# A change to a kernel

A Trainium2 kernel in Tile. Each change is traced through the code before it is run; then its result is given, and at the end why.

## The inputs

The reference program's inputs, by name, type and shape:

~~~text
x: float32 [4, 1024, 512]
cond_1024: float32 [4, 512]
mask_BxS_bf1: bool [4, 1024]
L0_cond_torus_dist: float32 [1, 1024, 1024]
L0_cond_ln1_g: float32 [512]
L0_cond_ln1_b: float32 [512]
L0_cond_Wqkv: float32 [512, 1536]
L0_cond_Wout: float32 [512, 512]
L0_cond_torus_scale: float32 [16]
L0_cond_ln2_g: float32 [512]
L0_cond_ln2_b: float32 [512]
L0_cond_W1: float32 [512, 2048]
L0_cond_b1: float32 [2048]
L0_cond_W2: float32 [2048, 512]
L0_cond_b2: float32 [512]
L0_cond_Wt: float32 [512, 1024]
L0_cond_bt: float32 [1024]
L1_cond_g1: float32 [512]
L1_cond_w_ada1: float32 [1024, 512]
L1_cond_b_ada1: float32 [1024]
L1_cond_w_qkv: float32 [1536, 512]
L1_cond_b_qkv: float32 [1536]
L1_cond_w_proj: float32 [512, 512]
L1_cond_b_proj: float32 [512]
L1_cond_g2: float32 [512]
L1_cond_w_ada2: float32 [1024, 512]
L1_cond_b_ada2: float32 [1024]
L1_cond_w_fc1: float32 [2048, 512]
L1_cond_b_fc1: float32 [2048]
L1_cond_w_fc2: float32 [512, 2048]
L1_cond_b_fc2: float32 [512]
~~~

## The kernel

This version passes the check below.

~~~python
from contextlib import ExitStack
import concourse.bass as bass
import concourse.tile as tile
from concourse import mybir
from concourse._compat import with_exitstack
from concourse.masks import make_identity
F32 = mybir.dt.float32
BF16 = mybir.dt.bfloat16
U8 = mybir.dt.uint8
AF = mybir.ActivationFunctionType
ALU = mybir.AluOpType
AX = mybir.AxisListType
PSUM = bass.MemoryType.PSUM
DRAM = bass.MemoryType.DRAM
P = 128
B, L, D, H, F = 4, 1024, 512, 16, 2048
HD = D // H
KT = D // P
FT = F // P
LT = L // P
NT = B * LT
NHG = D // P
HPG = H // NHG
QC = 256
NQ = QC // P
EPS = 1e-5
RMS_EPS = 1e-6
BIG = 1e30
MAGIC = 12582912.0
SCALE = float(HD) ** -0.5
@with_exitstack
def two_blocks(ctx: ExitStack, tc: tile.TileContext, a: dict, out: bass.AP):
    nc = tc.nc
    const = ctx.enter_context(tc.tile_pool(name="const", bufs=1))
    dram = ctx.enter_context(tc.tile_pool(name="dram", bufs=1, space=DRAM))
    def column(name, n):
        t = const.tile([P, n], F32, name=f"col_{name}")
        nc.scalar.dma_start(t, a[name].rearrange("(t p) -> p t", p=P))
        return t
    def row(pool, name, parts=P):
        v = a[name]
        t = pool.tile([parts, v.shape[0]], F32, name=f"row_{name}")
        nc.scalar.dma_start(t, v.partition_broadcast(parts))
        return t
    ident = const.tile([P, P], F32, name="ident")
    make_identity(nc, ident)
    identb = const.tile([P, P], BF16, name="identb")
    nc.vector.tensor_copy(identb, ident)
    ones = const.tile([P, P], F32, name="ones")
    nc.gpsimd.memset(ones, 1.0)
    eps_ln = const.tile([P, 1], F32, name="eps_ln")
    nc.gpsimd.memset(eps_ln, EPS)
    eps_rms = const.tile([P, 1], F32, name="eps_rms")
    nc.gpsimd.memset(eps_rms, RMS_EPS)
    g1c, b1c = column("L0_cond_ln1_g", KT), column("L0_cond_ln1_b", KT)
    g2c, b2c = column("L0_cond_ln2_g", KT), column("L0_cond_ln2_b", KT)
    btc = column("L0_cond_bt", 2 * KT)
    bf1c = column("L0_cond_b1", FT)
    tscale = row(const, "L0_cond_torus_scale")
    mod_a = const.tile([P, KT, B], F32, name="mod_a")
    mod_b = const.tile([P, KT, B], F32, name="mod_b")
    ada_rows = {
        n: [dram.tile([2, D], F32, name=f"ada{n}_{b}") for b in range(B)] for n in (1, 2)
    }
    x1 = [dram.tile([P, D], F32, name=f"x1_{t}") for t in range(NT)]
    def copy(i, o, x):
        if i % 2:
            nc.vector.tensor_copy(o, x)
        else:
            nc.scalar.copy(o, x)
    def norm_stats(small, xs):
        n = len(xs)
        mv = small.tile([P, n, 2], F32, name="mv")
        for i, x in enumerate(xs):
            st = small.tile([P, 6], F32, name="bnst")
            nc.vector.bn_stats(st, x)
            nc.vector.bn_aggr(mv[:, i, :], st)
        rstd = small.tile([P, n], F32, name="rstd")
        nc.scalar.activation(rstd, mv[:, :, 1], AF.Sqrt, bias=eps_ln)
        nc.vector.reciprocal(rstd, rstd)
        return mv, rstd
    def rms_stats(small, junk, xs):
        n = len(xs)
        rstd = small.tile([P, n], F32, name="rms")
        for i, x in enumerate(xs):
            sq = junk.tile([P, D], F32, name="sq")
            nc.scalar.activation(sq, x, AF.Square, accum_out=rstd[:, i : i + 1])
        nc.scalar.activation(rstd, rstd, AF.Sqrt, bias=eps_rms, scale=1.0 / D)
        nc.vector.reciprocal(rstd, rstd)
        return rstd
    def quantise(small, src, dst, wmean):
        n = src.shape[0]
        am = small.tile([n, 1], F32, name="am")
        nc.vector.tensor_reduce(am, src, AX.X, ALU.max, apply_absolute_value=True)
        nc.vector.tensor_scalar_max(am, am, EPS)
        s = small.tile([n, 1], F32, name="qs")
        nc.vector.reciprocal(s, am)
        nc.vector.tensor_scalar_mul(s, s, 127.0)
        nc.vector.tensor_scalar(src, src, s, MAGIC, ALU.mult, ALU.add)
        nc.gpsimd.tensor_scalar(dst, src, 1.0, -MAGIC, ALU.mult, ALU.add)
        deq = small.tile([n, 1], F32, name="deq")
        nc.vector.tensor_scalar(deq, am, wmean[:n], 1.0 / 127.0, ALU.mult, ALU.mult)
        return deq
    def ternary(stage, small, psum, name, dsts):
        src = a[name].rearrange("(t p) n -> p t n", p=P)
        kt, n = src.shape[1], src.shape[2]
        w = stage.tile([P, kt, n], F32, name="wstage", tag="wstage")
        part = small.tile([P, kt], F32, name=f"part_{name}")
        for t in range(kt):
            nc.sync.dma_start(w[:, t, :], src[:, t, :])
        for t in range(kt):
            nc.vector.tensor_reduce(
                part[:, t : t + 1], w[:, t, :], AX.X, ALU.add, apply_absolute_value=True
            )
        tot = psum.tile([P, kt], F32, name="mm", tag="mm")
        nc.tensor.matmul(tot, lhsT=ones, rhs=part, start=True, stop=True)
        mean = const.tile([P, 1], F32, name=f"mean_{name}")
        nc.vector.tensor_reduce(mean, tot, AX.X, ALU.add)
        nc.vector.tensor_scalar(mean, mean, 1.0 / (kt * P * n), EPS, ALU.mult, ALU.max)
        s = small.tile([P, 1], F32, name=f"ws_{name}")
        nc.vector.reciprocal(s, mean)
        for t in range(kt):
            nc.vector.tensor_scalar(w[:, t, :], w[:, t, :], s, 1.0, ALU.mult, ALU.min)
            nc.vector.tensor_scalar(w[:, t, :], w[:, t, :], -1.0, MAGIC, ALU.max, ALU.add)
            if t % 2:
                nc.gpsimd.tensor_scalar(dsts[t], w[:, t, :], 1.0, -MAGIC, ALU.mult, ALU.add)
            else:
                nc.scalar.activation(dsts[t], w[:, t, :], AF.Copy, bias=-MAGIC)
        return mean
    def attention(pools, b, qkv, softmax, o_tiles):
        small, pts, ots, ps_s, ps_mm, ps_acc = pools
        steps = [
            (hg, qc, j, qi)
            for hg in range(NHG)
            for qc in range(L // QC)
            for j in range(HPG)
            for qi in range(NQ)
        ]
        heads, sums, pt, acc, exps = {}, {}, {}, {}, {}
        def first(step):
            hg, qc, j, qi = step
            if hg not in heads:
                heads[hg] = qkv(hg)
            qT, kT, _ = heads[hg]
            if j == 0 and qi == 0:
                sums[hg, qc] = small.tile([P, NQ, HPG], F32, name="sums")
            rows = slice(j * HD, (j + 1) * HD)
            qt = qc * NQ + qi
            s = ps_s.tile([P, L], F32, name="scores", tag="s")
            for c in range(L // 512):
                nc.tensor.matmul(
                    s[:, bass.ts(c, 512)],
                    lhsT=qT[rows, bass.ts(qt, P)],
                    rhs=kT[rows, bass.ts(c, 512)],
                    start=True,
                    stop=True,
                )
            exps[step] = softmax(s, hg * HPG + j, qt, sums[hg, qc][:, qi, j : j + 1])
        def second(step):
            hg, qc, j, qi = step
            e = exps.pop(step)
            if qi == 0:
                pt[hg, qc, j] = pts.tile([P, LT, QC], F32, name="pt")
            p_t = pt[hg, qc, j]
            for half in range(2):
                tr = ps_mm.tile([P, LT // 2, P], F32, name="tr", tag="mm")
                for k in range(LT // 2):
                    nc.tensor.transpose(
                        tr[:, k, :], e[:, bass.ts(half * (LT // 2) + k, P)], ident
                    )
                nc.vector.tensor_scalar_max(
                    p_t[:, bass.ts(half, LT // 2), bass.ts(qi, P)], tr, 0.0
                )
            if qi < NQ - 1:
                return
            if j == 0:
                acc[hg, qc] = ps_acc.tile([P, QC], F32, name="acc", tag="acc")
            v = heads[hg][2]
            for k in range(LT):
                nc.tensor.matmul(
                    acc[hg, qc][j * HD : (j + 1) * HD, :],
                    lhsT=v[:, k, j * HD : (j + 1) * HD],
                    rhs=p_t[:, k, :],
                    start=(k == 0),
                    stop=(k == LT - 1),
                )
            del pt[hg, qc, j]
            if j < HPG - 1:
                return
            o_t = ots.tile([P, QC], F32, name="o_t")
            nc.scalar.copy(o_t, acc.pop((hg, qc)))
            r = sums.pop((hg, qc))
            nc.vector.reciprocal(r, r)
            nc.vector.tensor_scalar_max(r, r, 0.0)
            tr = ps_mm.tile([P, NQ, P], F32, name="tr_o", tag="mm")
            for q in range(NQ):
                nc.tensor.transpose(tr[:, q, :], o_t[:, bass.ts(q, P)], ident)
            for q in range(NQ):
                nc.vector.tensor_tensor(
                    o_tiles[qc * NQ + q][:, bass.ts(hg, P)].rearrange(
                        "p (j d) -> p j d", j=HPG
                    ),
                    tr[:, q, :].rearrange("p (j d) -> p j d", j=HPG),
                    r[:, q, :].unsqueeze(2).to_broadcast([P, HPG, HD]),
                    ALU.mult,
                )
        lag = 2
        for i in range(len(steps) + lag):
            if i < len(steps):
                first(steps[i])
            if i >= lag:
                second(steps[i - lag])
    with ExitStack() as st:
        wp = st.enter_context(tc.tile_pool(name="l0w", bufs=1))
        wqkv = wp.tile([P, KT, 3 * D], F32, name="wqkv")
        wout = wp.tile([P, KT, D], F32, name="wout")
        dist = wp.tile([P, LT, L], F32, name="dist")
        maskb = wp.tile([P, L], F32, name="maskb")
        xp = st.enter_context(tc.tile_pool(name="l0x", bufs=LT))
        def load_x(b):
            xs = []
            for t in range(LT):
                x = xp.tile([P, D], F32, name="x_in")
                nc.sync.dma_start(x, a["x"][b, bass.ts(t, P), :])
                xs.append(x)
            return xs
        with tc.tile_pool(name="ada", bufs=1) as ap, tc.tile_pool(
            name="ada_st", bufs=2
        ) as stage, tc.tile_pool(name="ada_ps", bufs=2, space=PSUM) as ps:
            gT = ap.tile([P, KT, B], F32, name="gT")
            nc.sync.dma_start(gT, a["condT"].rearrange("(t p) b -> p t b", p=P))
            c = ap.tile([B, D], F32, name="cond")
            nc.sync.dma_start(c, a["cond_1024"])
            wt = ap.tile([P, KT, 2 * D], F32, name="wt")
            nc.sync.dma_start(wt, a["L0_cond_Wt"].rearrange("(t p) n -> p t n", p=P))
            xs = load_x(0)
            nc.scalar.activation(gT, gT, AF.Gelu_apprx_tanh)
            tp_ps = ps.tile([P, 2 * KT, B], F32, name="tp_ps", tag="mm")
            for m in range(2 * KT):
                for k in range(KT):
                    nc.tensor.matmul(
                        tp_ps[:, m, :],
                        lhsT=wt[:, k, bass.ts(m, P)],
                        rhs=gT[:, k, :],
                        start=(k == 0),
                        stop=(k == KT - 1),
                    )
            tp = ap.tile([P, 2 * KT, B], F32, name="tp")
            nc.vector.tensor_tensor(
                tp, tp_ps, btc.unsqueeze(2).to_broadcast([P, 2 * KT, B]), ALU.add
            )
            for o, v in ((mod_a, g1c), (mod_b, b1c)):
                nc.vector.scalar_tensor_tensor(
                    o, tp[:, :KT, :], 1.0, v.unsqueeze(2).to_broadcast([P, KT, B]),
                    ALU.add, ALU.mult,
                )
            nc.vector.tensor_tensor(mod_b, mod_b, tp[:, KT:, :], ALU.add)
            cq = ap.tile([B, D], BF16, name="cq")
            one = ap.tile([P, 1], F32, name="one")
            nc.gpsimd.memset(one, 1.0)
            c_deq = quantise(ap, c, cq, one)
            cqT_ps = ps.tile([P, KT, B], BF16, name="cqT_ps", tag="mm")
            for k in range(KT):
                nc.tensor.transpose(cqT_ps[:, k, :], cq[:, bass.ts(k, P)], identb[:B, :B])
            cqT = ap.tile([P, KT, B], BF16, name="cqT")
            nc.vector.tensor_copy(cqT, cqT_ps)
            for n in (1, 2):
                wb = ap.tile([P, KT, 2 * D], BF16, name=f"wada{n}")
                name = f"L1_cond_w_ada{n}"
                mean = ternary(stage, ap, ps, name, [wb[:, k, :] for k in range(KT)])
                bias = row(ap, f"L1_cond_b_ada{n}", B)
                gain = row(ap, f"L1_cond_g{n}", B)
                deq = ap.tile([B, 1], F32, name=f"deq{n}")
                nc.vector.tensor_tensor(deq, c_deq, mean[:B], ALU.mult)
                emb = ap.tile([B, 2, D], F32, name=f"emb{n}")
                for half in range(2):
                    e_ps = ps.tile([B, D], F32, name="e_ps", tag="mm")
                    for k in range(KT):
                        nc.tensor.matmul(
                            e_ps,
                            lhsT=cqT[:, k, :],
                            rhs=wb[:, k, bass.ts(half, D)],
                            start=(k == 0),
                            stop=(k == KT - 1),
                        )
                    nc.vector.scalar_tensor_tensor(
                        emb[:, half, :], e_ps, deq, bias[:, bass.ts(half, D)],
                        ALU.mult, ALU.add,
                    )
                nc.vector.scalar_tensor_tensor(
                    emb[:, 0, :], emb[:, 0, :], 1.0, gain, ALU.add, ALU.mult
                )
                for b in range(B):
                    nc.sync.dma_start(ada_rows[n][b], emb[b : b + 1, :, :])
        for k in range(KT):
            nc.sync.dma_start(wqkv[:, k, :], a["L0_cond_Wqkv"][bass.ts(k, P), :])
        for t in range(LT):
            nc.sync.dma_start(dist[:, t, :], a["L0_cond_torus_dist"][0, bass.ts(t, P), :])
        nc.sync.dma_start(wout, a["L0_cond_Wout"].rearrange("(t p) n -> p t n", p=P))
        tmp = st.enter_context(tc.tile_pool(name="l0t", bufs=2))
        hp = st.enter_context(tc.tile_pool(name="l0h", bufs=1))
        qkvp = st.enter_context(tc.tile_pool(name="l0qkv", bufs=1))
        sp = st.enter_context(tc.tile_pool(name="l0s", bufs=4))
        pts = st.enter_context(tc.tile_pool(name="l0pt", bufs=2))
        op = st.enter_context(tc.tile_pool(name="l0o", bufs=LT))
        small = st.enter_context(tc.tile_pool(name="l0small", bufs=4))
        ps_s = st.enter_context(tc.tile_pool(name="l0ps_s", bufs=2, space=PSUM))
        ps_mm = st.enter_context(tc.tile_pool(name="l0ps_mm", bufs=3, space=PSUM))
        ps_acc = st.enter_context(tc.tile_pool(name="l0ps_acc", bufs=1, space=PSUM))
        for b in range(B):
            if b:
                xs = load_x(b)
            m8 = tmp.tile([P, L], U8, name="m8", bufs=1)
            nc.sync.dma_start(m8, a["mask"][b].partition_broadcast(P))
            nc.vector.tensor_scalar(maskb, m8, -BIG, BIG, ALU.mult, ALU.add)
            mv, rstd = norm_stats(small, xs)
            hT = hp.tile([P, KT, L], F32, name="hT")
            for half in range(2):
                xh = []
                for t in range(half * 4, half * 4 + 4):
                    x = tmp.tile([P, D], F32, name="xh", bufs=5)
                    nc.vector.tensor_scalar(
                        x, xs[t], mv[:, t, 0:1], rstd[:, t : t + 1], ALU.subtract, ALU.mult
                    )
                    xh.append(x)
                for k in range(KT):
                    tr = ps_mm.tile([P, 4, P], F32, name="tr_x", tag="mm")
                    for i in range(4):
                        nc.tensor.transpose(tr[:, i, :], xh[i][:, bass.ts(k, P)], ident)
                    nc.scalar.activation(
                        hT[:, k, bass.ts(half, 512)],
                        tr.rearrange("p t q -> p (t q)"),
                        AF.Identity,
                        scale=mod_a[:, k, b : b + 1],
                        bias=mod_b[:, k, b : b + 1],
                    )
            def qkv(hg):
                qT = qkvp.tile([P, L], F32, name="qT")
                kT = qkvp.tile([P, L], F32, name="kT")
                v = qkvp.tile([P, LT, P], F32, name="v", bufs=2)
                for half in range(2):
                    for n, o in ((0, qT), (1, kT)):
                        mm = ps_mm.tile([P, 512], F32, name="qk_ps", tag="mm")
                        for k in range(KT):
                            nc.tensor.matmul(
                                mm,
                                lhsT=wqkv[:, k, bass.ds(n * D + hg * P, P)],
                                rhs=hT[:, k, bass.ts(half, 512)],
                                start=(k == 0),
                                stop=(k == KT - 1),
                            )
                        if n == 0:
                            nc.scalar.mul(o[:, bass.ts(half, 512)], mm, -SCALE)
                        else:
                            nc.vector.tensor_copy(o[:, bass.ts(half, 512)], mm)
                    mm = ps_mm.tile([P, 4, P], F32, name="v_ps", tag="mm")
                    for i in range(4):
                        for k in range(KT):
                            nc.tensor.matmul(
                                mm[:, i, :],
                                lhsT=hT[:, k, bass.ts(half * 4 + i, P)],
                                rhs=wqkv[:, k, bass.ds(2 * D + hg * P, P)],
                                start=(k == 0),
                                stop=(k == KT - 1),
                            )
                    nc.scalar.copy(v[:, half * 4 : half * 4 + 4, :], mm)
                return qT, kT, v
            def softmax(s, h, qt, total):
                e = sp.tile([P, L], F32, name="e")
                nc.gpsimd.tensor_scalar(
                    e, dist[:, qt, :], tscale[:, h : h + 1], 1.0, ALU.mult, ALU.mult
                )
                nc.gpsimd.tensor_tensor(e, e, maskb, ALU.add)
                low = small.tile([P, 1], F32, name="low")
                nc.vector.tensor_tensor_reduce(
                    out=e, in0=s, in1=e, op0=ALU.add, op1=ALU.min, scale=1.0,
                    scalar=3.0e38, accum_out=low,
                )
                nc.scalar.activation(e, e, AF.Exp, bias=low, scale=-1.0, accum_out=total)
                return e
            o_tiles = [op.tile([P, D], F32, name="o") for _ in range(LT)]
            attention((small, pts, tmp, ps_s, ps_mm, ps_acc), b, qkv, softmax, o_tiles)
            for t in range(LT):
                tr = ps_mm.tile([P, KT, P], F32, name="tr_ot", tag="mm")
                for k in range(KT):
                    nc.tensor.transpose(tr[:, k, :], o_tiles[t][:, bass.ts(k, P)], ident)
                oT = tmp.tile([P, KT, P], F32, name="oT")
                copy(t, oT, tr)
                mm = ps_mm.tile([P, D], F32, name="out_ps", tag="mm")
                for k in range(KT):
                    nc.tensor.matmul(
                        mm, lhsT=oT[:, k, :], rhs=wout[:, k, :],
                        start=(k == 0), stop=(k == KT - 1),
                    )
                nc.vector.tensor_tensor(xs[t], mm, xs[t], ALU.add)
                nc.sync.dma_start(x1[b * LT + t], xs[t])
    xr_pool = ctx.enter_context(tc.tile_pool(name="xr", bufs=1))
    xr = [xr_pool.tile([P, D], F32, name=f"xr_{t}") for t in range(NT)]
    w1p = ctx.enter_context(tc.tile_pool(name="l1w", bufs=1))
    wq1 = w1p.tile([P, KT, NHG, 3 * P], BF16, name="wq1")
    wp1 = w1p.tile([P, KT, D], BF16, name="wp1")
    with ExitStack() as st:
        wp = st.enter_context(tc.tile_pool(name="f0w", bufs=1))
        w1 = wp.tile([P, KT, F], F32, name="w1")
        w2 = wp.tile([P, FT, D], F32, name="w2")
        hp = st.enter_context(tc.tile_pool(name="f0h", bufs=1))
        tmp = st.enter_context(tc.tile_pool(name="f0t", bufs=3))
        stage = st.enter_context(tc.tile_pool(name="f0st", bufs=1))
        small = st.enter_context(tc.tile_pool(name="f0small", bufs=2))
        ps_mm = st.enter_context(tc.tile_pool(name="f0ps", bufs=4, space=PSUM))
        ps_acc = st.enter_context(tc.tile_pool(name="f0ps_acc", bufs=1, space=PSUM))
        TB = 4
        b2r = row(wp, "L0_cond_b2")
        def norm(blk):
            xs = xr[blk * TB : blk * TB + TB]
            for i, x in enumerate(xs):
                nc.sync.dma_start(x, x1[blk * TB + i])
            mv, rstd = norm_stats(small, xs)
            xh = []
            for i in range(TB):
                x = tmp.tile([P, D], F32, name="xh", bufs=5)
                nc.vector.tensor_scalar(
                    x, xs[i], mv[:, i, 0:1], rstd[:, i : i + 1], ALU.subtract, ALU.mult
                )
                xh.append(x)
            return xh
        def turn(xh):
            hT = hp.tile([P, KT, TB * P], F32, name="hT")
            for k in range(KT):
                tr = ps_mm.tile([P, TB, P], F32, name="tr", tag="mm")
                for i in range(TB):
                    nc.tensor.transpose(tr[:, i, :], xh[i][:, bass.ts(k, P)], ident)
                nc.vector.tensor_scalar(
                    hT[:, k, :], tr.rearrange("p t q -> p (t q)"),
                    g2c[:, k : k + 1], b2c[:, k : k + 1], ALU.mult, ALU.add,
                )
            return hT
        def ffn(blk, hT):
            accs = [ps_acc.tile([P, D], F32, name=f"acc{i}") for i in range(TB)]
            hid = {}
            for f in range(FT + 1):
                if f < FT:
                    mm = ps_mm.tile([P, TB * P], F32, name="h_ps", tag="mm")
                    for k in range(KT):
                        nc.tensor.matmul(
                            mm, lhsT=w1[:, k, bass.ts(f, P)], rhs=hT[:, k, :],
                            start=(k == 0), stop=(k == KT - 1),
                        )
                    hid[f] = tmp.tile([P, TB * P], F32, name="hid")
                    nc.scalar.activation(
                        hid[f], mm, AF.Gelu_apprx_tanh, bias=bf1c[:, f : f + 1]
                    )
                if f:
                    g = hid.pop(f - 1)
                    for i in range(TB):
                        nc.tensor.matmul(
                            accs[i], lhsT=g[:, bass.ts(i, P)], rhs=w2[:, f - 1, :],
                            start=(f == 1), stop=(f == FT),
                        )
            for i in range(TB):
                x = xr[blk * TB + i]
                nc.vector.tensor_tensor(x, accs[i], x, ALU.add)
                nc.gpsimd.tensor_tensor(x, x, b2r, ALU.add)
        xh = norm(0)
        for k in range(KT):
            nc.sync.dma_start(w1[:, k, :], a["L0_cond_W1"][bass.ts(k, P), :])
        for f in range(0, FT, 4):
            nc.sync.dma_start(
                w2[:, f : f + 4, :],
                a["L0_cond_W2"][f * P : (f + 4) * P, :].rearrange("(t p) n -> p t n", p=P),
            )
        hT = turn(xh)
        nblk = NT // TB
        for blk in range(nblk):
            if blk + 1 < nblk:
                xh = norm(blk + 1)
            ffn(blk, hT)
            if blk + 1 < nblk:
                hT = turn(xh)
            if blk == 0:
                mean_q = ternary(
                    stage, small, ps_mm, "w_qkv",
                    [wq1[:, k].rearrange("p g n -> p (g n)") for k in range(KT)],
                )
            if blk == 1:
                mean_p = ternary(
                    stage, small, ps_mm, "w_proj", [wp1[:, k, :] for k in range(KT)]
                )
    def modulate(pool, x, rstd, rows):
        xn = pool.tile([P, D], F32, name="xn")
        nc.vector.scalar_tensor_tensor(xn, x, rstd, rows[:, 0, :], ALU.mult, ALU.mult)
        nc.gpsimd.tensor_tensor(xn, xn, rows[:, 1, :], ALU.add)
        return xn
    def ada_load(pool, n, b):
        t = pool.tile([P, 2, D], F32, name="ada")
        for i in range(2):
            nc.sync.dma_start(t[:, i, :], ada_rows[n][b][i].partition_broadcast(P))
        return t
    with ExitStack() as st:
        cp = st.enter_context(tc.tile_pool(name="a1c", bufs=1))
        bq = row(cp, "b_qkv")
        bp = row(cp, "L1_cond_b_proj")
        adap = st.enter_context(tc.tile_pool(name="a1ada", bufs=2))
        tmp = st.enter_context(tc.tile_pool(name="a1t", bufs=2))
        hp = st.enter_context(tc.tile_pool(name="a1h", bufs=1))
        qkvp = st.enter_context(tc.tile_pool(name="a1qkv", bufs=1))
        sp = st.enter_context(tc.tile_pool(name="a1s", bufs=3))
        pts = st.enter_context(tc.tile_pool(name="a1pt", bufs=2))
        op = st.enter_context(tc.tile_pool(name="a1o", bufs=LT))
        small = st.enter_context(tc.tile_pool(name="a1small", bufs=4))
        ps_s = st.enter_context(tc.tile_pool(name="a1ps_s", bufs=2, space=PSUM))
        ps_mm = st.enter_context(tc.tile_pool(name="a1ps_mm", bufs=3, space=PSUM))
        ps_acc = st.enter_context(tc.tile_pool(name="a1ps_acc", bufs=1, space=PSUM))
        def turn_bf16(i, q, dst):
            tr = ps_mm.tile([P, KT, P], BF16, name="tr_q", tag="mm")
            for k in range(KT):
                nc.tensor.transpose(tr[:, k, :], q[:, bass.ts(k, P)], identb)
            copy(i, dst, tr)
        for b in range(B):
            xs = xr[b * LT : (b + 1) * LT]
            rows = ada_load(adap, 1, b)
            rstd = rms_stats(small, tmp, xs)
            xqT = hp.tile([P, KT, L], BF16, name="xqT")
            deqs = []
            for t in range(LT):
                xn = modulate(tmp, xs[t], rstd[:, t : t + 1], rows)
                xq = tmp.tile([P, D], BF16, name="xq")
                with_deq = small.tile([P, 1], F32, name="deq_x", bufs=2 * LT)
                nc.vector.tensor_copy(with_deq, quantise(small, xn, xq, mean_q))
                deqs.append(with_deq)
                turn_bf16(t, xq, xqT[:, :, bass.ts(t, P)])
            def qkv(hg):
                qT = qkvp.tile([P, L], F32, name="qT")
                kT = qkvp.tile([P, L], F32, name="kT")
                v = qkvp.tile([P, LT, P], F32, name="v", bufs=2)
                cols = bq[:, bass.ts(hg, 3 * P)]
                for half in range(2):
                    tr = ps_s.tile([P, 2, 4, P], F32, name="tr_qk", tag="s")
                    for i in range(4):
                        t = half * 4 + i
                        mm = ps_mm.tile([P, 3 * P], F32, name="qkv_ps", tag="mm")
                        for k in range(KT):
                            nc.tensor.matmul(
                                mm, lhsT=xqT[:, k, bass.ts(t, P)], rhs=wq1[:, k, hg, :],
                                start=(k == 0), stop=(k == KT - 1),
                            )
                        qk = tmp.tile([P, 2 * P], F32, name="qk", bufs=3)
                        nc.vector.scalar_tensor_tensor(
                            qk, mm[:, : 2 * P], deqs[t], cols[:, : 2 * P], ALU.mult, ALU.add
                        )
                        nc.vector.scalar_tensor_tensor(
                            v[:, t, :], mm[:, 2 * P :], deqs[t], cols[:, 2 * P :],
                            ALU.mult, ALU.add,
                        )
                        for n in range(2):
                            nc.tensor.transpose(tr[:, n, i, :], qk[:, bass.ts(n, P)], ident)
                    nc.scalar.mul(
                        qT[:, bass.ts(half, 512)], tr[:, 0].rearrange("p t q -> p (t q)"), SCALE
                    )
                    nc.scalar.copy(
                        kT[:, bass.ts(half, 512)], tr[:, 1].rearrange("p t q -> p (t q)")
                    )
                return qT, kT, v
            def softmax(s, h, qt, total):
                e = sp.tile([P, L], F32, name="e")
                low = small.tile([P, 1], F32, name="low")
                nc.vector.tensor_reduce(low, s, AX.X, ALU.max, negate=True)
                nc.scalar.activation(e, s, AF.Exp, bias=low, accum_out=total)
                return e
            o_tiles = [op.tile([P, D], F32, name="o") for _ in range(LT)]
            attention((small, pts, tmp, ps_s, ps_mm, ps_acc), b, qkv, softmax, o_tiles)
            for t in range(LT):
                oq = tmp.tile([P, D], BF16, name="xq")
                deq = quantise(small, o_tiles[t], oq, mean_p)
                oqT = tmp.tile([P, KT, P], BF16, name="oqT")
                turn_bf16(t, oq, oqT)
                mm = ps_mm.tile([P, D], F32, name="out_ps", tag="mm")
                for k in range(KT):
                    nc.tensor.matmul(
                        mm, lhsT=oqT[:, k, :], rhs=wp1[:, k, :],
                        start=(k == 0), stop=(k == KT - 1),
                    )
                nc.vector.scalar_tensor_tensor(xs[t], mm, deq, xs[t], ALU.mult, ALU.add)
                nc.gpsimd.tensor_tensor(xs[t], xs[t], bp, ALU.add)
    with ExitStack() as st:
        wp = st.enter_context(tc.tile_pool(name="f1w", bufs=1))
        w1 = wp.tile([P, KT, F], BF16, name="wf1")
        w2 = wp.tile([P, FT, D], BF16, name="wf2")
        b1r = row(wp, "L1_cond_b_fc1")
        b2r = row(wp, "L1_cond_b_fc2")
        small = st.enter_context(tc.tile_pool(name="f1small", bufs=4))
        ps_mm = st.enter_context(tc.tile_pool(name="f1ps", bufs=4, space=PSUM))
        ps_tr = st.enter_context(tc.tile_pool(name="f1ps_tr", bufs=2, space=PSUM))
        ps_o = st.enter_context(tc.tile_pool(name="f1ps_o", bufs=2, space=PSUM))
        with tc.tile_pool(name="f1st", bufs=2) as stage:
            mean_1 = ternary(stage, small, ps_mm, "w_fc1", [w1[:, k, :] for k in range(KT)])
            mean_2 = ternary(stage, small, ps_mm, "w_fc2", [w2[:, k, :] for k in range(FT)])
        adap = st.enter_context(tc.tile_pool(name="f1ada", bufs=2))
        tmp = st.enter_context(tc.tile_pool(name="f1t", bufs=3))
        def head(t, rstd, rows):
            xn = modulate(tmp, xr[t], rstd, rows)
            xq = tmp.tile([P, D], BF16, name="xq")
            deq = quantise(small, xn, xq, mean_1)
            tr = ps_tr.tile([P, KT, P], BF16, name="tr_x", tag="tr")
            for k in range(KT):
                nc.tensor.transpose(tr[:, k, :], xq[:, bass.ts(k, P)], identb)
            xqT = tmp.tile([P, KT, P], BF16, name="xqT")
            nc.scalar.copy(xqT, tr)
            h = tmp.tile([P, F], F32, name="h")
            for c in range(F // 512):
                mm = ps_mm.tile([P, 512], F32, name="h_ps", tag="mm")
                for k in range(KT):
                    nc.tensor.matmul(
                        mm, lhsT=xqT[:, k, :], rhs=w1[:, k, bass.ts(c, 512)],
                        start=(k == 0), stop=(k == KT - 1),
                    )
                hc = h[:, bass.ts(c, 512)]
                nc.vector.scalar_tensor_tensor(
                    hc, mm, deq, b1r[:, bass.ts(c, 512)], ALU.mult, ALU.add
                )
                nc.scalar.activation(hc, hc, AF.Gelu)
            hq = tmp.tile([P, F], BF16, name="hq")
            return hq, quantise(small, h, hq, mean_2)
        def tail(t, hq, deq):
            hqT = tmp.tile([P, FT, P], BF16, name="hqT")
            for half in range(2):
                tr = ps_tr.tile([P, FT // 2, P], BF16, name="tr_h", tag="tr")
                for k in range(FT // 2):
                    nc.tensor.transpose(
                        tr[:, k, :], hq[:, bass.ts(half * (FT // 2) + k, P)], identb
                    )
                nc.scalar.copy(hqT[:, bass.ts(half, FT // 2), :], tr)
            mm = ps_o.tile([P, D], F32, name="o_ps", tag="o")
            for k in range(FT):
                nc.tensor.matmul(
                    mm, lhsT=hqT[:, k, :], rhs=w2[:, k, :],
                    start=(k == 0), stop=(k == FT - 1),
                )
            x = xr[t]
            nc.vector.scalar_tensor_tensor(x, mm, deq, x, ALU.mult, ALU.add)
            nc.gpsimd.tensor_tensor(x, x, b2r, ALU.add)
            nc.sync.dma_start(out[t // LT, bass.ts(t % LT, P), :], x)
        before = None
        for b in range(B):
            rows = ada_load(adap, 2, b)
            rstd = rms_stats(small, tmp, xr[b * LT : (b + 1) * LT])
            for t in range(LT):
                now = (b * LT + t, *head(b * LT + t, rstd[:, t : t + 1], rows))
                if before is not None:
                    tail(*before)
                before = now
        tail(*before)
_PLAIN = [
    "x", "cond_1024", "L0_cond_torus_dist", "L0_cond_ln1_g", "L0_cond_ln1_b", "L0_cond_Wqkv",
    "L0_cond_Wout", "L0_cond_torus_scale", "L0_cond_ln2_g", "L0_cond_ln2_b", "L0_cond_W1",
    "L0_cond_b1", "L0_cond_W2", "L0_cond_b2", "L0_cond_Wt", "L0_cond_bt", "L1_cond_g1",
    "L1_cond_b_ada1", "L1_cond_b_proj", "L1_cond_g2", "L1_cond_b_ada2", "L1_cond_b_fc1",
    "L1_cond_b_fc2",
]
def kernel(**inputs):
    import numpy as _np
    import concourse.bacc as _bacc
    from concourse.bass_utils import run_bass_kernel_spmd as _run
    given = {k: _np.asarray(v) for k, v in inputs.items()}
    host = {k: given[k] for k in _PLAIN}
    host["condT"] = given["cond_1024"].T
    host["mask"] = given["mask_BxS_bf1"].view(_np.uint8)
    host["L1_cond_w_ada1"] = given["L1_cond_w_ada1"].T
    host["L1_cond_w_ada2"] = given["L1_cond_w_ada2"].T
    host["w_qkv"] = (
        given["L1_cond_w_qkv"].reshape(3, NHG, P, D).transpose(3, 1, 0, 2).reshape(D, 3 * D)
    )
    host["b_qkv"] = given["L1_cond_b_qkv"].reshape(3, NHG, P).transpose(1, 0, 2).reshape(3 * D)
    host["w_proj"] = given["L1_cond_w_proj"].T
    host["w_fc1"] = given["L1_cond_w_fc1"].T
    host["w_fc2"] = given["L1_cond_w_fc2"].T
    nc = _bacc.Bacc("TRN2", target_bir_lowering=False, num_devices=1)
    arrays, args = {}, {}
    for name, v in host.items():
        v = _np.ascontiguousarray(v)
        arrays[f"in_{name}_dram"] = v
        args[name] = nc.dram_tensor(
            f"in_{name}_dram", v.shape, mybir.dt.from_np(v.dtype), kind="ExternalInput"
        ).ap()
    out = nc.dram_tensor("out_0_dram", (B, L, D), F32, kind="ExternalOutput").ap()
    with tile.TileContext(nc) as tc:
        two_blocks(tc, args, out)
    r = _run(nc, [arrays], core_ids=[0])
    return r.results[0]["out_0_dram"]
~~~

## The check

Each version is built for the chip and then run in the instruction-level simulator with its race detector on. The run must end, and the outputs must be finite and agree with the reference within bounds. A version can fail by a data race, a semaphore race, a deadlock, NaN or inf, wrong values, a read of memory that it has not written, or a refusal by the build. The simulator fills memory that was never written with NaN and refuses most reads of bytes that still belong to an earlier tile. Tile gives a tile its slot at its first write; tiles of one tag take their slots in the order in which the code first writes them, while other ready work may be reordered; a deadlock over slots is found when the kernel is built.

## Change 1, to the kernel above

~~~diff
--- before.py
+++ after.py
@@ -88,7 +88,7 @@
         nc.scalar.activation(rstd, rstd, AF.Sqrt, bias=eps_rms, scale=1.0 / D)
         nc.vector.reciprocal(rstd, rstd)
         return rstd
-    def quantise(small, src, dst, wmean):
+    def quantise(small, src, dst, wmean, keep=1):
         n = src.shape[0]
         am = small.tile([n, 1], F32, name="am")
         nc.vector.tensor_reduce(am, src, AX.X, ALU.max, apply_absolute_value=True)
@@ -98,7 +98,7 @@
         nc.vector.tensor_scalar_mul(s, s, 127.0)
         nc.vector.tensor_scalar(src, src, s, MAGIC, ALU.mult, ALU.add)
         nc.gpsimd.tensor_scalar(dst, src, 1.0, -MAGIC, ALU.mult, ALU.add)
-        deq = small.tile([n, 1], F32, name="deq")
+        deq = small.tile([n, 1], F32, name="deq", tag=f"deq{keep}", bufs=keep * small.bufs)
         nc.vector.tensor_scalar(deq, am, wmean[:n], 1.0 / 127.0, ALU.mult, ALU.mult)
         return deq
     def ternary(stage, small, psum, name, dsts):
@@ -525,9 +525,7 @@
             for t in range(LT):
                 xn = modulate(tmp, xs[t], rstd[:, t : t + 1], rows)
                 xq = tmp.tile([P, D], BF16, name="xq")
-                with_deq = small.tile([P, 1], F32, name="deq_x", bufs=2 * LT)
-                nc.vector.tensor_copy(with_deq, quantise(small, xn, xq, mean_q))
-                deqs.append(with_deq)
+                deqs.append(quantise(small, xn, xq, mean_q, keep=4))
                 turn_bf16(t, xq, xqT[:, :, bass.ts(t, P)])
             def qkv(hg):
                 qT = qkvp.tile([P, L], F32, name="qT")
~~~

### Trace

1. The diff, hunk by hunk.
 - Hunk 1: `quantise` gains `keep=1`; no memory touched.
 - Hunk 2: `deq` changes from the default tag to `tag=f"deq{keep}"` with `bufs=keep * small.bufs`. It touches pool tags `deq1` and `deq4` in whichever pool is passed as `small`.
 - Hunk 3: in the layer-1 attention, the `deq_x` tile (16 slots) and its `tensor_copy` go; `deqs` now holds the `deq` tile itself, from `keep=4`.

2. Which pools reach `quantise`, and with what `bufs`? The conditioning call `quantise(ap, c, cq, one)` uses pool `ada`, `bufs=1`: tag `deq1`, 1 slot. The a1 calls use `a1small`, `bufs=4`: `deq4` with 16 slots for the input, `deq1` with 4 for the output projection. The f1 calls use `f1small`, `bufs=4`: `deq1` with 4. Per-tile `bufs=` is already used in passing lines such as `name="xh", bufs=5`, and `tag=` likewise. The new name is the read of `small.bufs`. The pool is built with keyword `bufs`; whether the object exposes it under that name is not shown by a printed line. That is a residual risk, not a finding.

3. Does a tag collide? In pool `ada` there are tiles named `deq1` and `deq2`: `deq = ap.tile([B, 1], F32, name=f"deq{n}")` for n in (1, 2). A tile without a tag has a default tag from its name (the variable or the given name). The call `quantise(ap, c, cq, one)` now makes a tile with tag `deq1` in the same pool `ap`, one slot. For n = 1 the ada loop allocates name `deq1`. If the default tag is the name, both tiles share one slot of `bufs=1`.

4. Is the default tag the name or the assigned variable? The code settles it: `[... x1_{t}]` style tiles such as `xr = [xr_pool.tile([P, D], F32, name=f"xr_{t}") ...]` live together in a `bufs=1` pool with no tag, and `mean = const.tile(..., name=f"mean_{name}")` is live for several weights in `bufs=1`. These could not coexist under one variable tag, so the name is the tag. Thus the explicit tag `deq1` and the named tile `deq1` do coincide.

5. Lifetimes in that slot. `c_deq` is written by the `tensor_scalar` ending `quantise`. Its reads are `nc.vector.tensor_tensor(deq, c_deq, mean[:B], ALU.mult)` at n = 1 and again at n = 2. At n = 1 the output `deq` (name `deq1`) is first written by that same instruction that reads `c_deq`. The first write needs the slot; the slot is freed only when every accessor of `c_deq` has finished, including the n = 1 read, which is that very instruction, and the n = 2 read after it. The release of `c_deq` therefore depends on the instruction waiting for the release. That is a cycle.

6. Could a second slot open it? `bufs=keep * small.bufs` is 1 * 1 = 1, and the ada `deq1` tile takes the pool's `bufs=1`. Either figure gives one slot. Before the change, `c_deq` had tag `deq`, distinct from `deq1` and `deq2`, so no sharing occurred.

7. Shapes: `c_deq` is `[n, 1]` with n = 4 and the ada tile is `[B, 1]`, also 4 by 1 F32.

8. Remaining place: `deqs` in a1. Per batch 8 `deq4` tiles are allocated; 16 slots hold two batches. Batch b = 2 tile 0 takes the slot of b = 0 tile 0, whose last readers are the `scalar_tensor_tensor` calls in `qkv(3)` of b = 0, earlier in code order. Nothing later in b = 0 reads them, and the output projection uses `deq1` with 4 slots, each consumed in its own trip. That closes at 16, the same count as the removed `deq_x`.

9. Operands: `deqs[t]` is `[P, 1]` F32 written by VectorE and read as a pointer scalar by VectorE; Tile places the semaphore for this same-engine read after write. The removed copy held no other wait. The f1 calls keep `deq` 4 deep, with `tail` one trip behind, and each trip allocates two `deq1`: at most three or four are live. Head t+1 allocates its first and second while the `deq` of trip t stays live until `tail`, three tiles in all, within 4. That depth is unchanged from before.

10. Weighing: the a1 intent is sound, but the generated tag meets an existing name in pool `ada`. The cycle of step 5 is certain on any schedule, because the waiting instruction itself reads the tile to be released, and it is found when the kernel is built. Forecast: a deadlock over the slot of `deq1`. The remaining doubt is whether `small.bufs` is readable, which would be a build refusal instead.

Verdict before the run: it deadlocks (chance of passing: 5 in 100).

### Result

The version deadlocked.

~~~text
DeadlockException: Deadlock detected!
Tile deq1_263 (needed by I-264, InstTensorTensor from kernel.py::274) is waiting for a slot of tag 'deq1' (without tag= or offset=, a tile's tag is its name) of pool 'ada' (bufs=1); all of that tag's slots are held by deq_220.
Tile mm_294 (needed by I-295, InstMatmult from kernel.py::116) is waiting for a slot of tag 'mm' (without tag= or offset=, a tile's tag is its name) of pool 'ada_ps' (bufs=2); all of that tag's slots are held by e_ps_266, e_ps_272.
Tile x_in_4291 (needed by I-4292, InstDMACopy from kernel.py::224) is waiting for a slot of tag 'x_in' (without tag= or offset=, a tile's tag is its name) of pool 'l0x' (bufs=8); all of that tag's slots are held by x_in_154, x_in_156, x_in_158, x_in_160, x_in_162, x_in_164, x_in_166, x_in_168.
If the tiles on a line above must be live at the same time, raise bufs= for their tag or give some of them another tag.
  line 684, in kernel: with tile.TileContext(nc) as tc:
~~~

## Trying a fix

Step 5 found this fault: `deq1_263`, needed by I-264, is the ada loop's tile at n = 1, and `deq_220` is `c_deq`, holding the one slot of tag `deq1` in pool `ada`. A repair can give `quantise` a tag that no tile name matches.

~~~diff
--- before.py
+++ after.py
@@ -99,5 +99,5 @@
         nc.vector.tensor_scalar(src, src, s, MAGIC, ALU.mult, ALU.add)
         nc.gpsimd.tensor_scalar(dst, src, 1.0, -MAGIC, ALU.mult, ALU.add)
-        deq = small.tile([n, 1], F32, name="deq", tag=f"deq{keep}", bufs=keep * small.bufs)
+        deq = small.tile([n, 1], F32, name="deq", tag=f"deq_keep{keep}", bufs=keep * small.bufs)
         nc.vector.tensor_scalar(deq, am, wmean[:n], 1.0 / 127.0, ALU.mult, ALU.mult)
         return deq
~~~

Tags `deq_keep1` and `deq_keep4` match no name in `ada`, `a1small` or `f1small`, so `c_deq` has its own slot through both reads, as before the change. The build reached the deadlock search, so `small.bufs` was readable. The slots in `a1small` number 16 and 4, as with `deq_x` and `deq`, so space does not grow. The risk left is the removed copy in layer 1, where 8 live tiles per batch fit 16 slots. It should pass. Chance of passing: 95 in 100.

The patched version passed the check.

The run confirms the new tag: the build finishes and the check passes, though the patched version was not run on a chip. The patch cures the fault. It restores the separate slot of `c_deq`, adds no order and gives up no part of the change: `deqs` still holds the tiles of `quantise` with no copy. The 16-slot `deq_keep4` passed together with the rename. No printed line shows another such clash.

## Why change 1 failed

The deciding rule stands in the message: a tile made without `tag=` or `offset=` has its name as its tag. An explicit tag equal to such a name in the same pool, with the same `bufs`, therefore shares its slots. With one slot, a tile whose first write reads the slot's holder waits for itself.

Before the change `quantise` used the default tag `deq`, which differs from `deq1` and `deq2`, so each tile in `ada` had its own slot.

On a chip. The build stops while the instructions are being ordered, so no program exists and nothing reaches a chip.

The trace in hindsight. The forecast was right. Step 5 decided it, after steps 3 and 4 found the clash of names. The counts hold: 1 * 1 = 1 slot in `ada` and 4 * 4 = 16 in `a1small`, equal to the removed `2 * LT`.

Two open doubts are settled. `small.bufs` is readable, since the failing build got as far as the search for a slot, and the patched version, which still reads it, passed. The default tag is the name, which step 4 inferred from the tiles in `bufs=1` pools; the message states it.

To carry over. When a change gives a helper's tile a generated tag, evaluate it for each call and compare it with the names of untagged tiles in the pool passed in. Where they match, and the tiles have the same `bufs`, the tiles share that tag's slots. With one slot, check whether any access of the first tile is the second tile's first write or has to wait for it, directly or through other tiles.
